# A change to a kernel

A Trainium2 kernel in Tile for eight cores. Each change is traced through the code before it is run; then its result is given, and at the end why.

## The kernel

This version passes the check below. Parts that the changes do not touch are left out, as marked.

~~~python
import math
from concourse import mybir
import concourse.bass as bass
AF = mybir.ActivationFunctionType
OP = mybir.AluOpType
AX = mybir.AxisListType
F32 = mybir.dt.float32
F32R = mybir.dt.float32r
BF16 = mybir.dt.bfloat16
RG = [list(range(8))]
LNEXP = "natural_log_exp_and_others"
SIGM = "sigmoid_and_others"
GELU = "gelu_and_others"
N_ITER = 10
CN = 256
def input_shard_spec():
    return {"L0_attn_x": (("core_a", "core_b", "hbm"), None, None)}
def kernel(tc, ins, outs):
    nc = tc.nc
    with nc.allow_low_precision(reason="bf16 data path with fp32 accumulation"):
        with tc.manual_schedule(engines={mybir.EngineType.Activation}):
            _kernel(nc, tc, ins, outs)
def _kernel(nc, tc, ins, outs):
    V, S, G, T = nc.vector, nc.scalar, nc.gpsimd, nc.tensor
    out = outs[0]
    cpool_cm = tc.sbuf_pool(name="const", bufs=1)
    cp = cpool_cm.__enter__()
# ... lines 28 to 30 left out
    lp = l0_cm.__enter__()
    ps_cm = tc.psum_pool(name="ps0", bufs=1)
    ps = ps_cm.__enter__()
    def bank(name, tag, bufs, shape=(128, 2, CN), dt=F32):
        return ps.tile(list(shape), dt, name=name, tag=tag, bufs=bufs)
    def setup_bank(name, shape, dt=F32):
        return ps.tile(list(shape), dt, name=name, tag="g", bufs=3)
    xt_tok = lp.tile([128, 4, 256], BF16, name="xt_tok")
    nc.sync.dma_start(out=xt_tok[:], in_=ins["L0_attn_x"][0].rearrange("(t p) d -> p t d", p=128))
    cwr = lp.tile([6, 512], BF16, name="cwr")
    nc.scalar.dma_start(out=cwr[:], in_=ins["L0_attn_conv_w"][:, :, :].flatten().rearrange("(r q) -> r q", q=512))
    rows = lp.tile([128, 128], BF16, name="rows")
# ... lines 43 to 52 left out
    NR = r0
    wraw = {}
    for l in range(3):
        for n in ("wr", "wi", "wo"):
            t = lp.tile([128, 2, 256], BF16, name=f"raw_{n}{l}")
            nc.sync.dma_start(out=t[:], in_=ins[f"L0_attn_{n}_w"][l].rearrange("(t p) i -> p t i", p=128))
            wraw[n, l] = t
    wg = cp.tile([128, 2, 8], BF16, name="wg")
    nc.sync.dma_start(out=wg[:], in_=ins["L0_ffn_Wg"][:, :].rearrange("(t p) e -> p t e", p=128))
    w1a = wap.tile([128, 8, 2, 512], BF16, name="w1a")
    w2a = wap.tile([128, 8, 4, 256], BF16, name="w2a")
    wqkv = {}
    for n in ("q", "k", "v"):
        t = cp.tile([128, 2, 256], BF16, name=f"w{n}")
        nc.sync.dma_start(out=t[:], in_=ins[f"L1_attn_W{n}"][:, :].rearrange("(t p) i -> p t i", p=128))
        wqkv[n] = t
    rel = lp.tile([128, 4, 16], BF16, name="rel")
# ... lines 70 to 72 left out
    gb_row = cp.tile([1, 2, 256], BF16, name="gb_row")
    nc.sync.dma_start(out=gb_row[:, 0, :], in_=ins["L1_attn_gamma"][:].rearrange("(o d) -> o d", o=1))
    nc.sync.dma_start(out=gb_row[:, 1, :], in_=ins["L1_attn_beta"][:].rearrange("(o d) -> o d", o=1))
    rtw = cp.tile([128, 2, 16], BF16, name="rtw")
    nc.sync.dma_start(out=rtw[:], in_=ins["L1_ffn_router_w"][:, :].rearrange("(t p) e -> p t e", p=128))
    rtb = cp.tile([1, 16], BF16, name="rtb")
    nc.sync.dma_start(out=rtb[:], in_=ins["L1_ffn_router_b"][:].rearrange("(o d) -> o d", o=1))
    b1r = cp.tile([64, 128], BF16, name="b1r")
    nc.sync.dma_start(out=b1r[:], in_=ins["L1_ffn_b1"][:, :].flatten().rearrange("(r p) -> r p", p=128))
    b2r = cp.tile([128, 256], BF16, name="b2r")
# ... lines 83 to 88 left out
    ident = cp.tile([128, 128], F32, name="ident")
    G.memset(ident[:], 0.0)
    G.affine_select(out=ident[:], in_=ident[:], compare_op=OP.not_equal, fill=1.0, base=0,
                    pattern=[[-1, 128]], channel_multiplier=1)
    identb = cp.tile([128, 128], BF16, name="identb")
    V.tensor_copy(identb[:], ident[:])
    identr = lp.tile([128, 128], F32R, name="identr")
    V.tensor_copy(identr[:], ident[:])
    cst = cp.tile([128, 8], F32, name="cst")
    for i, v in enumerate((1e-6, 1e-12, 1e-5, -80.0, 1e-3)):
        G.memset(cst[:, i:i + 1], v)
    c_eps6, c_eps12, c_eps5, c_m80, c_eps3 = (cst[:, i:i + 1] for i in range(5))
    xs = lp.tile([128, 2, 516], F32R, name="xs0", tag="xs", bufs=2)
    xT = lp.tile([128, 2, 512], F32, name="xT")
# ... lines 103 to 106 left out
    cw = cp.tile([128, 4, 6], F32, name="cw")
    V.tensor_copy(cw[:], cwp[:, :, 0:6])
    diag = lp.tile([128, 24, 128], F32R, name="diag")
    def mk_diag(l, eng):
        for k in range(4):
            for d in range(2):
                eng.tensor_scalar(diag[:, (l * 4 + k) * 2 + d, :], ident[:], cw[:, k, l * 2 + d:l * 2 + d + 1], None, OP.mult)
    xps = []
    for d in range(2):
        pt = setup_bank(f"xp{d}", (128, 512), BF16)
# ... lines 117 to 119 left out
        xps.append(pt)
    mk_diag(0, V)
    rowsr = lp.tile([128, 128], F32R, name="rowsr")
    V.tensor_copy(rowsr[:], rows[:])
    wT = {}
    def mk_wT(l, n, eng):
        t = lp.tile([128, 2, 256], F32R, name=f"T_{n}{l}")
        pt = setup_bank(f"wtp_{n}{l}", (128, 2, 256), BF16)
        for it in range(2):
            for ot in range(2):
                T.transpose(pt[:, it, ot * 128:(ot + 1) * 128], wraw[n, l][:, ot, it * 128:(it + 1) * 128], identb[:])
        if eng is S:
            S.copy(t[:], pt[:])
        else:
            V.tensor_copy(t[:], pt[:])
        wT[n, l] = t
    mk_wT(0, "wr", V)
    mk_wT(0, "wi", S)
    vp = setup_bank("vp", (128, 128), BF16)
    T.transpose(vp[:, :NR], rows[0:NR, :], identb[0:NR, 0:NR])
    vec = cp.tile([128, NR], F32, name="vec")
    V.tensor_copy(vec[:], vp[:, :NR])
    o = voff["L0_attn_log_a"]
    c8 = cp.tile([128, 6], F32, name="c8")
    S.activation(c8[:], vec[:, o:o + 6], AF.Sigmoid)
    V.tensor_single_scalar(c8[:], c8[:], 1e-19, op=OP.max)
    S.preload_act_table_set(LNEXP)
    S.activation(c8[:], c8[:], AF.Ln)
    V.tensor_single_scalar(c8[:], c8[:], 8.0, op=OP.mult)
    S.preload_act_table_set(SIGM)
    onw = voff["L0_attn_norm_w"]
    ow = voff["L0_attn_norm_out_w"]
    ones_d = cp.tile([128, 128], F32R, name="ones_d")
    onesf = cp.tile([128, 128], F32, name="onesf")
    onesb = cp.tile([128, 128], BF16, name="onesb")
    w2n = lp.tile([128, 2, 128], F32R, name="w2n")
    eps_d = lp.tile([128, 128], F32R, name="eps_d")
    nwo = cp.tile([128, 2], F32, name="nwo")
    def setup_rms():
        G.memset(onesf[:], 1.0 / 256)
        G.tensor_copy(ones_d[:], onesf[:])
        G.memset(onesb[:], 1.0)
        nw2 = cp.tile([128, 2], F32, name="nw2")
        V.tensor_tensor(nw2[:], vec[:, onw + 4:onw + 6], vec[:, onw + 4:onw + 6], OP.mult)
        V.tensor_tensor(nwo[:], vec[:, onw + 4:onw + 6], vec[:, ow:ow + 2], OP.mult)
        for d in range(2):
            G.tensor_scalar(w2n[:, d, :], onesf[:], nw2[:, d:d + 1], None, OP.mult)
        G.tensor_scalar(eps_d[:], onesf[:], 1e-6, None, OP.mult)
    def bias_mm(dst, i):
        T.matmul(dst, lhsT=rowsr[:], rhs=identr[:, i:i + 1].to_broadcast([128, CN]), start=True, stop=False)
    st_ = {}
    def stage_conv(l, c, xs):
        xc = bank(f"xc{l}{c}", "xc", 2)
        for d in range(2):
            bias_mm(xc[:, d, :], voff["L0_attn_conv_b"] + l * 2 + d)
            for k in range(4):
                T.matmul(xc[:, d, :], lhsT=diag[:, (l * 4 + k) * 2 + d, :], rhs=xs[:, d, 1 + k + c * CN:1 + k + c * CN + CN],
                         start=False, stop=(k == 3))
        st_["xc", l, c] = xc
    def stage_a(l, c):
        xc = st_["xc", l, c]
        xcr = lp.tile([128, 2, CN], F32R, name=f"xcr{l}{c}", tag="xcr", bufs=2)
        S.copy(xcr[:], xc[:])
        g = []
        for n, key in (("wr", "L0_attn_wr_b"), ("wi", "L0_attn_wi_b")):
            p = bank(f"{n}{l}{c}", "g", 3)
            for m in range(2):
                bias_mm(p[:, m, :], voff[key] + l * 2 + m)
                for k in range(2):
                    T.matmul(p[:, m, :], lhsT=wT[n, l][:, k, m * 128:(m + 1) * 128], rhs=xcr[:, k, :], start=False, stop=(k == 1))
            r = lp.tile([128, 2, CN], F32, name=f"s{n}{l}{c}", tag="s" + n, bufs=2)
            S.activation(r[:], p[:], AF.Sigmoid)
            g.append(r)
        r, gi = g
        if c == 0:
            L = lp.tile([128, 2, 513], F32, name=f"L{l}", tag="L", bufs=1)
            G.memset(L[:, :, 0:1], 0.0)
            st_["L", l] = L
        L = st_["L", l]
        o0 = c * CN
        for d in range(2):
            V.tensor_scalar(r[:, d, :], r[:, d, :], c8[:, l * 2 + d:l * 2 + d + 1], math.log(1e-7), OP.mult, OP.max)
            V.tensor_tensor_scan(L[:, d, 1 + o0:1 + o0 + CN], r[:, d, :], c_m80.to_broadcast([128, CN]),
                                 L[:, d, o0:o0 + 1], OP.add, OP.max)
        df = lp.tile([128, 2, CN], F32, name=f"df{l}{c}", tag="df", bufs=2)
        V.tensor_tensor(df[:], L[:, :, 1 + o0:1 + o0 + CN], L[:, :, o0:o0 + CN], OP.subtract)
        V.tensor_tensor(gi[:], gi[:], xc[:], OP.mult)
        st_["a", l, c] = (r, gi, df)
    def stage_b1(l, c):
        r, gi, df = st_["a", l, c]
        S.activation(r[:], r[:], AF.Exp, scale=2.0)
        V.tensor_scalar(r[:], r[:], 1.0, -1e-6, OP.subtract, OP.min)
        S.activation(df[:], df[:], AF.Exp)
        S.activation(r[:], r[:], AF.Ln, scale=-1.0)
        S.activation(r[:], r[:], AF.Exp, scale=0.5)
        V.tensor_tensor(gi[:], gi[:], r[:], OP.mult)
        if c == 0:
            st_["h", l] = lp.tile([128, 2, 512], F32R, name=f"h{l}", tag="h", bufs=1)
        h = st_["h", l]
        o0 = c * CN
        for d in range(2):
            init = 0.0 if c == 0 else h[:, d, o0 - 1:o0].bitcast(F32)
            V.tensor_tensor_scan(h[:, d, o0:o0 + CN], df[:, d, :], gi[:, d, :], init, OP.mult, OP.add)
        y = bank(f"y{l}{c}", "y", 2)
        for m in range(2):
            for k in range(2):
                T.matmul(y[:, m, :], lhsT=wT["wo", l][:, k, m * 128:(m + 1) * 128], rhs=h[:, k, o0:o0 + CN], start=(k == 0), stop=(k == 1))
        st_["y", l, c] = y
    def stage_b2(l, c):
        y = st_["y", l, c]
        sq = lp.tile([128, 2, CN], F32R, name=f"sq{l}{c}", tag="sq", bufs=2)
        S.activation(sq[:], y[:], AF.Square)
        ms = bank(f"ms{l}{c}", "ms", 1, shape=(128, CN))
        if l < 2:
            for m in range(2):
                T.matmul(ms[:], lhsT=ones_d[:], rhs=sq[:, m, :], start=(m == 0), stop=(m == 1))
        else:
            for m in range(2):
                T.matmul(ms[:], lhsT=w2n[:, m, :], rhs=sq[:, m, :], start=(m == 0), stop=False)
            for m in range(2):
                T.matmul(ms[:], lhsT=eps_d[:], rhs=sq[:, m, :], start=False, stop=(m == 1))
        r = lp.tile([128, CN], F32, name=f"rstd{l}{c}", tag="rstd", bufs=2)
        S.activation(r[:], ms[:], AF.Ln, bias=c_eps6 if l < 2 else c_eps12)
        S.activation(r[:], r[:], AF.Exp, scale=-0.5)
        if l < 2:
            if c == 0:
                st_["xs", l + 1] = lp.tile([128, 2, 516], F32R, name=f"xs{l + 1}", tag="xs", bufs=2)
                G.memset(st_["xs", l + 1][:, :, 0:4].bitcast(F32), 0.0)
            xs = st_["xs", l + 1]
            for d in range(2):
                V.scalar_tensor_tensor(xs[:, d, 4 + c * CN:4 + (c + 1) * CN], y[:, d, :],
                                       vec[:, onw + l * 2 + d:onw + l * 2 + d + 1], r[:], OP.mult, OP.mult)
            stage_conv(l + 1, c, xs)
        else:
            st_["r", c] = r
    for c in range(2):
        stage_conv(0, c, xs)
    for l in range(3):
        for c in range(2):
            stage_a(l, c)
        if l == 0:
            for d in range(2):
                V.tensor_copy(xT[:, d, :], xs[:, d, 4:516].bitcast(F32))
            mk_wT(0, "wo", V)
            setup_rms()
            mk_diag(1, G)
            mk_diag(2, G)
        S.preload_act_table_set(LNEXP)
        for c in range(2):
            stage_b1(l, c)
        if l < 2:
            for n in ("wr", "wi", "wo"):
                mk_wT(l + 1, n, V)
        for c in range(2):
            stage_b2(l, c)
        if l < 2:
            S.preload_act_table_set(SIGM)
        if l == 0:
            b1p = setup_bank("b1p", (128, 64), BF16)
            T.transpose(b1p[:], b1r[:], identb[0:64, 0:64])
            b1 = cp.tile([128, 64], F32, name="b1")
            V.tensor_copy(b1[:], b1p[:])
            gbp = setup_bank("gbp", (128, 512))
            T.matmul(gbp[:], lhsT=onesb[0:1, :], rhs=gb_row[:].rearrange("o t d -> o (t d)"), start=True, stop=True)
            gbt = cp.tile([128, 2, 256], F32, name="gbt")
            V.tensor_copy(gbt[:], gbp[:].rearrange("p (t d) -> p t d", t=2))
            wpad = {}
            for n in ("q", "k"):
                t = cp.tile([128, 2, 16, 32], BF16, name=f"wpad{n}")
                G.memset(t[:], 0.0)
                G.tensor_copy(t[:, :, :, 0:16], wqkv[n][:].rearrange("p t (h c) -> p t h c", c=16))
                wpad[n] = t
            relr = lp.tile([128, 4, 16], BF16, name="relr")
            G.tensor_copy(relr[:], rel[:, :, ::-1])
            rT = setup_bank("rT", (16, 512), BF16)
            for t in range(4):
                T.transpose(rT[:, t * 128:(t + 1) * 128], relr[:, t, :], identb[:])
            vext = lp.tile([16, 1056], BF16, name="vext")
            V.memset(vext[:, 1023:1056], 0.0)
            V.tensor_copy(vext[:, 512:1023], rT[:, 0:511][:, ::-1])
            V.tensor_copy(vext[:, 0:512], rT[:, 510:511].to_broadcast([16, 512]))
            vscr = nc.dram_tensor("vscr", [16, 1056], BF16)
            nc.gpsimd.dma_start(out=vscr[:, :], in_=vext[:])
            wb = cp.tile([128, 4, 992], BF16, name="wb")
            for kt in range(4):
                nc.gpsimd.dma_start(out=wb[:, kt, :], in_=bass.AP(vscr, 4 * kt * 1056 + 31, [[1056, 4], [-1, 32], [1, 992]]))
            kones = cp.tile([128, 1], F32, name="kones")
            V.tensor_tensor(kones[:], ident[:, 16:17], ident[:, 48:49], OP.add)
            V.tensor_tensor(kones[:], kones[:], ident[:, 80:81], OP.add)
            V.tensor_tensor(kones[:], kones[:], ident[:, 112:113], OP.add)
            blk = cp.tile([128, 4, 16], BF16, name="blk")
            G.memset(blk[:], 0.0)
            for j in range(4):
                G.memset(blk[j * 32:(j + 1) * 32].rearrange("p g h -> p (g h)")[:, j::20], 1.0)
            sel = cp.tile([128, 4, 128], BF16, name="sel")
            G.tensor_copy(sel[:], identb[:, 0:4].unsqueeze(2).to_broadcast([128, 4, 128]))
            cT = cp.tile([128, 512], BF16, name="cT")
            G.memset(cT[:], 0.0)
            mod_i = lp.tile([128, 128], mybir.dt.int32, name="mod_i")
            G.iota(mod_i[:], pattern=[[1, 128]], base=128, channel_multiplier=-1)
            V.tensor_single_scalar(mod_i[:], mod_i[:], 7, op=OP.bitwise_and)
            same = cp.tile([128, 128], BF16, name="same")
            samef = lp.tile([128, 128], F32, name="samef")
            V.tensor_copy(samef[:], mod_i[:])
            V.tensor_single_scalar(same[:], samef[:], 0.0, op=OP.is_equal)
            jrow = cp.tile([128, N_ITER + 1, 3], F32, name="jrow")
            for it in range(N_ITER + 1):
                for j in range(3):
                    G.memset(jrow[:, it, j:j + 1], (j + 1) * 4.0 ** -(it + 1))
            wgf = cp.tile([128, 2, 8], F32, name="wgf")
            V.tensor_copy(wgf[:], wg[:])
    x1 = cp.tile([128, 2, 512], F32, name="x1")
    x1b = cp.tile([128, 2, 512], BF16, name="x1b")
    def perm_out(ap, c):
        v_ = ap.rearrange("p d (qb qa) -> p d qa qb", qb=16)[:, :, c * 16:(c + 1) * 16, ::-1]
        return v_
    def perm_in(ap):
        return ap.rearrange("p d (qa qb) -> p d qa qb", qb=16)
    for c in range(2):
        y, r = st_["y", 2, c], st_["r", c]
        v = lp.tile([128, 2, CN], F32, name=f"v1{c}", tag="swr", bufs=2)
        vsq = lp.tile([128, 2, CN], F32R, name=f"v1sq{c}", tag="sq", bufs=2)
# ... lines 342 to 345 left out
        mm = bank(f"mm{c}", "g", 3)
        for d in range(2):
            T.matmul(mm[:, 0, :], lhsT=onesf[:], rhs=v[:, d, :], start=(d == 0), stop=(d == 1))
        for d in range(2):
            T.matmul(mm[:, 1, :], lhsT=ones_d[:], rhs=vsq[:, d, :], start=(d == 0), stop=(d == 1))
        var = lp.tile([128, CN], F32, name=f"var1{c}", tag="var", bufs=2)
        S.activation(var[:], mm[:, 0, :], AF.Square)
        V.tensor_tensor(var[:], mm[:, 1, :], var[:], OP.subtract)
        S.activation(var[:], var[:], AF.Ln, bias=c_eps5)
        S.activation(var[:], var[:], AF.Exp, scale=-0.5)
        V.tensor_tensor(v[:], v[:], mm[:, 0, :].unsqueeze(1).to_broadcast([128, 2, CN]), OP.subtract)
        rb = var[:].rearrange("p (qa qb) -> p qa qb", qb=16).unsqueeze(1).to_broadcast([128, 2, 16, 16])
        for d in range(2):
            V.tensor_tensor(perm_out(x1[:], c)[:, d], perm_in(v[:])[:, d], rb[:, d], OP.mult)
    for d in range(2):
        V.tensor_copy(x1b[:, d, :], x1[:, d, :])
# ... lines 362 to 365 left out
    w1b = wp.tile([128, 16, 2, 512], BF16, name="w1b")
    w2b = wp.tile([128, 16, 4, 256], BF16, name="w2b")
    m0_cm = tc.sbuf_pool(name="m0", bufs=1)
    mp = m0_cm.__enter__()
    p0_cm = tc.psum_pool(name="ps1", bufs=1, reuse_waits="tile")
    p0 = p0_cm.__enter__()
    def small(name, shape, dt=F32):
        return p0.tile(list(shape), dt, name=name, tag="s", bufs=2)
    def big(name, shape):
        return p0.tile(list(shape), F32, name=name, tag="b", bufs=3)
# ... lines 376 to 379 left out
    sm = mp.tile([128, 4, 4], F32, name="sm")
    pr = mp.tile([128, 4, 8], F32, name="pr")
    pw = mp.tile([128, 4, 8], F32, name="pw")
# ... lines 383 to 390 left out
    allp = mp.tile([128, 8, 32], F32, name="allp")
# ... lines 392 to 395 left out
    pT = mp.tile([128, 256], F32, name="pT")
# ... lines 397 to 401 left out
    lo = mp.tile([128, 1], F32, name="lo")
    V.memset(lo[:], 0.0)
    thr = mp.tile([128, 3], F32, name="thr")
    V.tensor_copy(thr[:], jrow[:, 0, :])
    base = mp.tile([128, 3], F32, name="base")
    V.tensor_copy(base[:], jrow[:, 1, :])
    junk = mp.tile([128, 256], BF16, name="junk")
    junk3 = mp.tile([128, 3], F32, name="junk3")
    cnt = mp.tile([128, 3], BF16, name="cnt")
    nn = mp.tile([128, 1], F32, name="nn")
    for it in range(N_ITER):
# ... lines 413 to 423 left out
    thb = mp.tile([128, 128], F32, name="thb")
# ... lines 425 to 427 left out
    gt = mp.tile([128, 4, 8], F32, name="gt")
    pm = mp.tile([128, 4, 8], F32, name="pm")
# ... lines 430 to 437 left out
    gtb = mp.tile([128, 4, 8], F32, name="gtb")
    V.tensor_tensor(gtb[:], gt[:], pm[:], OP.mult)
    Y = mp.tile([128, 8, 4, 256], BF16, name="Y")
    def ffn1(e):
        hm = mp.tile([128, 4, 512], BF16, name=f"hm{e}", tag="hm", bufs=3)
        for f2 in range(2):
            p = big(f"h{e}{f2}", (128, 2, 512))
            for f in range(2):
                for k in range(2):
                    T.matmul(p[:, f, :], lhsT=w1a[:, e, k, (f2 * 2 + f) * 128:(f2 * 2 + f + 1) * 128], rhs=x1b[:, k, :],
                             start=(k == 0), stop=(k == 1))
            S.activation(hm[:, f2 * 2:f2 * 2 + 2, :], p[:], AF.Gelu)
        return hm
    def ffn2(e, hm):
        p = big(f"y{e}", (128, 4, 256))
        for t in range(4):
            for f in range(4):
                T.matmul(p[:, t, :], lhsT=hm[:, f, t * 128:(t + 1) * 128], rhs=w2a[:, e, f, :], start=(f == 0), stop=(f == 3))
        S.copy(Y[:, e], p[:])
# ... lines 457 to 464 left out
    for e in range(16):
        nc.sync.dma_start(out=w1b[:, e], in_=ins["L1_ffn_w1"][e].rearrange("(t p) f -> p t f", p=128))
        nc.sync.dma_start(out=w2b[:, e], in_=ins["L1_ffn_w2"][e].rearrange("(t p) d -> p t d", p=128))
    x2t = cp.tile([128, 4, 256], BF16, name="x2t")
    x2 = cp.tile([128, 2, 512], BF16, name="x2")
    dg = mp.tile([128, 4, 8, 128], BF16, name="dg")
    st = mp.tile([128, 4, 6], F32, name="st0")
    mv = mp.tile([128, 4, 2], F32, name="mv0")
    rs = mp.tile([128, 4, 1], F32, name="rs0")
# ... lines 474 to 486 left out
    def ln2(t):
        V.bn_stats(st[:, t, :], acc[:, t, :])
        V.bn_aggr(mv[:, t, :], st[:, t, :])
        S.activation(rs[:, t, :], mv[:, t, 1:2], AF.Ln, bias=c_eps5)
        S.activation(rs[:, t, :], rs[:, t, :], AF.Exp, scale=-0.5)
        V.tensor_scalar(x2t[:, t, :], acc[:, t, :], mv[:, t, 0:1], rs[:, t, 0:1], OP.subtract, OP.mult)
    def tr2(t):
        p = p0.tile([128, 256], BF16, name=f"x2p{t}", tag="s", bufs=2)
        for d in range(2):
            T.transpose(p[:, d * 128:(d + 1) * 128], x2t[:, t, d * 128:(d + 1) * 128], identb[:])
        S.copy(x2[:, :, t * 128:(t + 1) * 128], p[:].rearrange("p (d q) -> p d q", d=2))
# ... lines 498 to 509 left out
    def one(name, shape, dt=F32):
        return p1.tile(list(shape), dt, name=name, tag="o", bufs=2)
    def two(name, shape=(128, 2, 512), dt=F32):
        return p1.tile(list(shape), dt, name=name, tag="st", bufs=3)
    Q = ap.tile([128, 4, 512], BF16, name="Q")
    K = ap.tile([128, 4, 512], BF16, name="K")
    nq = two("nq", (16, 2, 512))
    for g in range(4):
# ... lines 518 to 524 left out
        sq = ap.tile([128, 2, 512], BF16, name=f"sqk{g}", tag="sqk", bufs=2)
# ... lines 526 to 529 left out
    nm = ap.tile([16, 4], F32, name="nm")
    V.tensor_reduce(nm[:, 0:2], nq[:], axis=AX.X, op=OP.max)
    V.tensor_tensor(nm[:, 2:3], nm[:, 0:1], nm[:, 1:2], OP.mult)
    nmb = ap.tile([16, 1], BF16, name="nmb")
# ... lines 534 to 536 left out
    flag = ap.tile([1, 1], mybir.dt.int32, name="flag")
    V.tensor_copy(flag[:], fp[:])
    Vt = ap.tile([128, 4, 16, 17], BF16, name="Vt")
# ... lines 540 to 545 left out
    xb = ap.tile([128, 4, 256], F32, name="xb")
# ... lines 547 to 549 left out
    with tc.If(safe < 16):
        mpad = ap.tile([128, 4, 128], BF16, name="mpad")
        mx = ap.tile([128, 4, 4], F32, name="mx")
# ... lines 553 to 565 left out
    oo = ap.tile([128, 4, 256], F32, name="oo")
    ob = ap.tile([128, 4, 256], F32, name="ob")
    def scores(g):
        P = [ap.tile([128, 2, 4, 512], BF16, name=f"P{g}{jp}", tag="P", bufs=4) for jp in range(2)]
        for k in range(4):
            for jp in range(2):
                p = two(f"st{g}{jp}{k}")
                for jj in range(2):
                    j = jp * 2 + jj
                    T.matmul(p[:, jj, :], lhsT=K[j * 32:j * 32 + 17, g, k * 128:(k + 1) * 128], rhs=Q[j * 32:j * 32 + 17, g, :],
                             start=True, stop=True, tile_position=(j * 32, 0))
                S.activation(P[jp][:, :, k, :], p[:], AF.Exp, scale=1.0 / 16)
        return P
    def bias_part(g):
        p = one(f"ob{g}", (128, 4, 4, 16))
        for t in range(4):
            for j in range(4):
                c0 = t * 128 + 32 * (g * 4 + j)
                for k in range(4):
                    T.matmul(p[:, t, j, :], lhsT=wb[:, k, c0:c0 + 128], rhs=Vt[:, k, g * 4 + j, 0:16], start=(k == 0), stop=(k == 3))
        V.tensor_copy(ob[:, :, g * 64:(g + 1) * 64].rearrange("p t (j c) -> p t j c", c=16), p[:])
    def pv(g, P):
# ... lines 588 to 593 left out
        rc = ap.tile([128, 4, 4], F32, name=f"rc{g}", tag="rc", bufs=2)
# ... lines 595 to 599 left out
    P = scores(0)
    for g in range(4):
# ... lines 602 to 604 left out
        P = nP
    st = ap.tile([128, 4, 6], F32, name="st")
    mv = ap.tile([128, 4, 2], F32, name="mv")
    rs = ap.tile([128, 4, 1], F32, name="rs")
    x3 = ap.tile([128, 4, 256], BF16, name="x3")
    x3T = cp.tile([128, 2, 512], BF16, name="x3T")
    def stats(src, t, eps_ap):
        V.bn_stats(st[:, t, :], src)
        V.bn_aggr(mv[:, t, :], st[:, t, :])
        S.activation(rs[:, t, :], mv[:, t, 1:2], AF.Ln, bias=eps_ap)
        S.activation(rs[:, t, :], rs[:, t, :], AF.Exp, scale=-0.5)
    def ln_a(t):
        stats(oo[:, t, :], t, c_eps3)
        V.scalar_tensor_tensor(oo[:, t, :], oo[:, t, :], mv[:, t, 0:1], gbt[:, 0, :], OP.subtract, OP.mult)
        V.scalar_tensor_tensor(oo[:, t, :], oo[:, t, :], rs[:, t, 0:1], xb[:, t, :], OP.mult, OP.add)
    def ln_b(t):
        stats(oo[:, t, :], t, c_eps5)
        V.tensor_scalar(x3[:, t, :], oo[:, t, :], mv[:, t, 0:1], rs[:, t, 0:1], OP.subtract, OP.mult)
    def tr3(t):
        p = one(f"x3t{t}", (128, 256), BF16)
        for d in range(2):
            T.transpose(p[:, d * 128:(d + 1) * 128], x3[:, t, d * 128:(d + 1) * 128], identb[:])
        S.copy(x3T[:, :, t * 128:(t + 1) * 128], p[:].rearrange("p (d q) -> p d q", d=2))
# ... lines 628 to 645 left out
    def aux(name, shape, dt=F32):
        return p2.tile(list(shape), dt, name=name, tag="x", bufs=2)
# ... lines 648 to 652 left out
    l1 = ep.tile([128, 4, 16], F32, name="l1")
    m8 = ep.tile([128, 4, 8], F32, name="m8")
    for t in range(4):
        V.max(m8[:, t, :], lg[:, t, :])
    ge = ep.tile([128, 4, 16], F32, name="ge")
# ... lines 658 to 661 left out
    s4 = ep.tile([128, 2, 4], F32, name="s4")
    V.tensor_reduce(s4[:, 0, :], l1[:], axis=AX.X, op=OP.add)
    V.reciprocal(s4[:, 1, :], s4[:, 0, :])
    cmb = ep.tile([128, 4, 16], BF16, name="cmb")
# ... lines 666 to 670 left out
    gb = ep.tile([128, 16, 512], BF16, name="gb")
    cscr = nc.dram_tensor("cscr", [16, 512], BF16)
# ... lines 673 to 675 left out
    mine = ep.tile([128, 4, 256], BF16, name="mine")
    every = ep.tile([128, 4, 8, 256], BF16, name="every")
    st = ep.tile([128, 4, 6], F32, name="st1")
    mv = ep.tile([128, 4, 2], F32, name="mv1")
    rs = ep.tile([128, 4, 1], F32, name="rs1")
    mhalf = ep.tile([128, 1], F32, name="mhalf")
# ... lines 682 to 684 left out
    with tc.collective(replica_groups=RG, shared_outs=[every[:]], sems=4) as cc:
        sems = cc.sems
        for c in range(2):
            cs = slice(c * 256, (c + 1) * 256)
            oacc = p2.tile([128, 2, 256], F32, name=f"oa{c}", tag="oa", bufs=2)
# ... lines 690 to 695 left out
            def up(e):
# ... lines 697 to 700 left out
                hm = ep.tile([128, 4, 256], BF16, name=f"hm{c}_{e}", tag="hm", bufs=4)
                for f2 in range(2):
                    p = p2.tile([128, 2, 256], F32, name=f"hh{c}_{e}{f2}", tag="hh", bufs=4)
# ... lines 704 to 712 left out
            def down(e, hm):
                for tt in range(2):
                    for f in range(4):
                        T.matmul(oacc[:, tt, :], lhsT=hm[:, f, tt * 128:(tt + 1) * 128], rhs=w2b[:, e, f, :],
                                 start=False, stop=(e == 15 and f == 3), skip_group_check=True)
# ... lines 718 to 738 left out
    p2_cm.__exit__(None, None, None)
# ... lines 740 to 743 left out
~~~

## The check

Each version is built for the chip and then run in the instruction-level simulator with its race detector on. The run must end, and the outputs must be finite and agree with the reference within bounds. A version can fail by a data race, a semaphore race, a deadlock, NaN or inf, wrong values, a read of memory that it has not written, or a refusal by the build. The simulator fills memory that was never written with NaN and refuses most reads of bytes that still belong to an earlier tile. Tile gives a tile its slot at its first write; tiles of one tag take their slots in the order in which the code first writes them, while other ready work may be reordered; a deadlock over slots is found when the kernel is built.

## Change 1, to the kernel above

~~~diff
--- before.py
+++ after.py
@@ -9,7 +9,7 @@
 BF16 = mybir.dt.bfloat16
 RG = [list(range(8))]
 LNEXP = "natural_log_exp_and_others"
-SIGM = "sigmoid_and_others"
+TANH = "exp_and_others"
 GELU = "gelu_and_others"
 N_ITER = 10
 CN = 256
@@ -18,8 +18,7 @@
 def kernel(tc, ins, outs):
     nc = tc.nc
     with nc.allow_low_precision(reason="bf16 data path with fp32 accumulation"):
-        with tc.manual_schedule(engines={mybir.EngineType.Activation}):
-            _kernel(nc, tc, ins, outs)
+        _kernel(nc, tc, ins, outs)
 def _kernel(nc, tc, ins, outs):
     V, S, G, T = nc.vector, nc.scalar, nc.gpsimd, nc.tensor
     out = outs[0]
@@ -31,6 +30,9 @@
     lp = l0_cm.__enter__()
     ps_cm = tc.psum_pool(name="ps0", bufs=1)
     ps = ps_cm.__enter__()
+    ACT_, DVE_ = mybir.EngineType.Activation, mybir.EngineType.DVE
+    order_cm = tc.manual_schedule(engines={ACT_, DVE_})
+    order_cm.__enter__()
     def bank(name, tag, bufs, shape=(128, 2, CN), dt=F32):
         return ps.tile(list(shape), dt, name=name, tag=tag, bufs=bufs)
     def setup_bank(name, shape, dt=F32):
@@ -66,7 +68,7 @@
         t = cp.tile([128, 2, 256], BF16, name=f"w{n}")
         nc.sync.dma_start(out=t[:], in_=ins[f"L1_attn_W{n}"][:, :].rearrange("(t p) i -> p t i", p=128))
         wqkv[n] = t
-    rel = lp.tile([128, 4, 16], BF16, name="rel")
+    rel = cp.tile([128, 4, 16], BF16, name="rel")
     V.memset(rel[:], 0.0)
     nc.sync.dma_start(out=rel[:, 0:3, :], in_=ins["L1_attn_rel_table"][0:384, :].rearrange("(t p) h -> p t h", p=128))
     nc.sync.dma_start(out=rel[0:127, 3, :], in_=ins["L1_attn_rel_table"][384:511, :])
@@ -95,9 +97,14 @@
     identr = lp.tile([128, 128], F32R, name="identr")
     V.tensor_copy(identr[:], ident[:])
     cst = cp.tile([128, 8], F32, name="cst")
-    for i, v in enumerate((1e-6, 1e-12, 1e-5, -80.0, 1e-3)):
+    for i, v in enumerate((1e-6, 1e-12, 1e-5, math.log(0.5), 1e-3)):
         G.memset(cst[:, i:i + 1], v)
-    c_eps6, c_eps12, c_eps5, c_m80, c_eps3 = (cst[:, i:i + 1] for i in range(5))
+    c_eps6, c_eps12, c_eps5, c_lnh, c_eps3 = (cst[:, i:i + 1] for i in range(5))
+    iot_i = lp.tile([128, 512], mybir.dt.int32, name="iot_i")
+    G.iota(iot_i[:], pattern=[[1, 512]], base=1, channel_multiplier=0)
+    iot = lp.tile([128, 512], F32, name="iot")
+    G.tensor_copy(iot[:], iot_i[:])
+    S.preload_act_table_set(LNEXP)
     xs = lp.tile([128, 2, 516], F32R, name="xs0", tag="xs", bufs=2)
     xT = lp.tile([128, 2, 512], F32, name="xT")
     V.memset(xs[:, :, 0:4].bitcast(F32), 0.0)
@@ -111,16 +118,13 @@
         for k in range(4):
             for d in range(2):
                 eng.tensor_scalar(diag[:, (l * 4 + k) * 2 + d, :], ident[:], cw[:, k, l * 2 + d:l * 2 + d + 1], None, OP.mult)
-    xps = []
     for d in range(2):
         pt = setup_bank(f"xp{d}", (128, 512), BF16)
         for t in range(4):
             T.transpose(pt[:, t * 128:(t + 1) * 128], xt_tok[:, t, d * 128:(d + 1) * 128], identb[:])
         S.copy(xs[:, d, 4:516], pt[:])
-        xps.append(pt)
+        G.tensor_copy(xT[:, d, :], xs[:, d, 4:516].bitcast(F32))
     mk_diag(0, V)
-    rowsr = lp.tile([128, 128], F32R, name="rowsr")
-    V.tensor_copy(rowsr[:], rows[:])
     wT = {}
     def mk_wT(l, n, eng):
         t = lp.tile([128, 2, 256], F32R, name=f"T_{n}{l}")
@@ -133,42 +137,63 @@
         else:
             V.tensor_copy(t[:], pt[:])
         wT[n, l] = t
-    mk_wT(0, "wr", V)
-    mk_wT(0, "wi", S)
     vp = setup_bank("vp", (128, 128), BF16)
     T.transpose(vp[:, :NR], rows[0:NR, :], identb[0:NR, 0:NR])
     vec = cp.tile([128, NR], F32, name="vec")
     V.tensor_copy(vec[:], vp[:, :NR])
+    rowsr = lp.tile([128, 128], F32R, name="rowsr")
+    V.tensor_copy(rowsr[:], rows[:])
     o = voff["L0_attn_log_a"]
+    la = vec[:, o:o + 6]
+    c4 = cp.tile([128, 6], F32, name="c4")
+    c4b = cp.tile([128, 6], F32, name="c4b")
     c8 = cp.tile([128, 6], F32, name="c8")
-    S.activation(c8[:], vec[:, o:o + 6], AF.Sigmoid)
-    V.tensor_single_scalar(c8[:], c8[:], 1e-19, op=OP.max)
-    S.preload_act_table_set(LNEXP)
-    S.activation(c8[:], c8[:], AF.Ln)
-    V.tensor_single_scalar(c8[:], c8[:], 8.0, op=OP.mult)
-    S.preload_act_table_set(SIGM)
+    nc4 = cp.tile([128, 6], F32, name="nc4")
+    rfl = cp.tile([128, 6], F32, name="rfl")
+    V.tensor_single_scalar(c4[:], la, -1.0, op=OP.mult)
+    V.tensor_tensor(c4b[:], la, c4[:], OP.min)
+    V.tensor_single_scalar(c4[:], c4[:], 0.0, op=OP.max)
+    S.activation(c4b[:], c4b[:], AF.Exp)
+    S.activation(c4b[:], c4b[:], AF.Ln, bias=1.0)
+    S.preload_act_table_set(TANH)
+    mk_wT(0, "wi", S)
+    mk_wT(0, "wr", V)
+    V.tensor_tensor(nc4[:], c4[:], c4b[:], OP.add)
+    V.tensor_scalar(nc4[:], nc4[:], 4.0, 1e-12, OP.mult, OP.max)
+    V.tensor_single_scalar(c4[:], nc4[:], -1.0, op=OP.mult)
+    V.tensor_single_scalar(c8[:], c4[:], 2.0, op=OP.mult)
+    V.reciprocal(rfl[:], c4[:])
+    V.tensor_scalar(rfl[:], rfl[:], math.log(1e-7), -1.0, OP.mult, OP.add)
     onw = voff["L0_attn_norm_w"]
     ow = voff["L0_attn_norm_out_w"]
+    mk_wT(0, "wo", V)
+    mk_wT(1, "wr", V)
+    mk_wT(1, "wi", V)
+    clampT = lp.tile([128, 6, 512], F32, name="clampT")
+    def mk_clamp(i):
+        G.tensor_scalar(clampT[:, i, :], iot[:], nc4[:, i:i + 1], -80.0, OP.mult, OP.add)
+    mk_clamp(0)
+    mk_clamp(1)
     ones_d = cp.tile([128, 128], F32R, name="ones_d")
     onesf = cp.tile([128, 128], F32, name="onesf")
     onesb = cp.tile([128, 128], BF16, name="onesb")
     w2n = lp.tile([128, 2, 128], F32R, name="w2n")
     eps_d = lp.tile([128, 128], F32R, name="eps_d")
     nwo = cp.tile([128, 2], F32, name="nwo")
+    G.memset(onesf[:], 1.0 / 256)
+    G.tensor_copy(ones_d[:], onesf[:])
+    G.memset(onesb[:], 1.0)
     def setup_rms():
-        G.memset(onesf[:], 1.0 / 256)
-        G.tensor_copy(ones_d[:], onesf[:])
-        G.memset(onesb[:], 1.0)
         nw2 = cp.tile([128, 2], F32, name="nw2")
-        V.tensor_tensor(nw2[:], vec[:, onw + 4:onw + 6], vec[:, onw + 4:onw + 6], OP.mult)
-        V.tensor_tensor(nwo[:], vec[:, onw + 4:onw + 6], vec[:, ow:ow + 2], OP.mult)
+        G.tensor_tensor(nw2[:], vec[:, onw + 4:onw + 6], vec[:, onw + 4:onw + 6], OP.mult)
+        G.tensor_tensor(nwo[:], vec[:, onw + 4:onw + 6], vec[:, ow:ow + 2], OP.mult)
         for d in range(2):
             G.tensor_scalar(w2n[:, d, :], onesf[:], nw2[:, d:d + 1], None, OP.mult)
         G.tensor_scalar(eps_d[:], onesf[:], 1e-6, None, OP.mult)
     def bias_mm(dst, i):
         T.matmul(dst, lhsT=rowsr[:], rhs=identr[:, i:i + 1].to_broadcast([128, CN]), start=True, stop=False)
     st_ = {}
-    def stage_conv(l, c, xs):
+    def conv(l, c, xs):
         xc = bank(f"xc{l}{c}", "xc", 2)
         for d in range(2):
             bias_mm(xc[:, d, :], voff["L0_attn_conv_b"] + l * 2 + d)
@@ -176,11 +201,15 @@
                 T.matmul(xc[:, d, :], lhsT=diag[:, (l * 4 + k) * 2 + d, :], rhs=xs[:, d, 1 + k + c * CN:1 + k + c * CN + CN],
                          start=False, stop=(k == 3))
         st_["xc", l, c] = xc
-    def stage_a(l, c):
-        xc = st_["xc", l, c]
+    def evac(l, c, eng):
         xcr = lp.tile([128, 2, CN], F32R, name=f"xcr{l}{c}", tag="xcr", bufs=2)
-        S.copy(xcr[:], xc[:])
-        g = []
+        if eng is S:
+            S.copy(xcr[:], st_["xc", l, c][:])
+        else:
+            V.tensor_copy(xcr[:], st_["xc", l, c][:])
+        st_["xcr", l, c] = xcr
+    def gates(l, c):
+        xcr = st_["xcr", l, c]
         for n, key in (("wr", "L0_attn_wr_b"), ("wi", "L0_attn_wi_b")):
             p = bank(f"{n}{l}{c}", "g", 3)
             for m in range(2):
@@ -188,9 +217,16 @@
                 for k in range(2):
                     T.matmul(p[:, m, :], lhsT=wT[n, l][:, k, m * 128:(m + 1) * 128], rhs=xcr[:, k, :], start=False, stop=(k == 1))
             r = lp.tile([128, 2, CN], F32, name=f"s{n}{l}{c}", tag="s" + n, bufs=2)
-            S.activation(r[:], p[:], AF.Sigmoid)
-            g.append(r)
-        r, gi = g
+            S.activation(r[:], p[:], AF.Tanh, scale=0.5)
+            st_[n, l, c] = r
+    def decay2(l, c):
+        a2 = lp.tile([128, 2, CN], F32, name=f"a2{l}{c}", tag="a2", bufs=2)
+        for d in range(2):
+            ci = l * 2 + d
+            S.activation(a2[:, d, :], st_["wr", l, c][:, d, :], AF.Exp, scale=c8[:, ci:ci + 1], bias=c8[:, ci:ci + 1])
+        st_["a2", l, c] = a2
+    def log_scan(l, c):
+        u = lp.tile([128, 2, CN], F32, name=f"u{l}{c}", tag="u", bufs=2)
         if c == 0:
             L = lp.tile([128, 2, 513], F32, name=f"L{l}", tag="L", bufs=1)
             G.memset(L[:, :, 0:1], 0.0)
@@ -198,34 +234,46 @@
         L = st_["L", l]
         o0 = c * CN
         for d in range(2):
-            V.tensor_scalar(r[:, d, :], r[:, d, :], c8[:, l * 2 + d:l * 2 + d + 1], math.log(1e-7), OP.mult, OP.max)
-            V.tensor_tensor_scan(L[:, d, 1 + o0:1 + o0 + CN], r[:, d, :], c_m80.to_broadcast([128, CN]),
-                                 L[:, d, o0:o0 + 1], OP.add, OP.max)
-        df = lp.tile([128, 2, CN], F32, name=f"df{l}{c}", tag="df", bufs=2)
-        V.tensor_tensor(df[:], L[:, :, 1 + o0:1 + o0 + CN], L[:, :, o0:o0 + CN], OP.subtract)
-        V.tensor_tensor(gi[:], gi[:], xc[:], OP.mult)
-        st_["a", l, c] = (r, gi, df)
-    def stage_b1(l, c):
-        r, gi, df = st_["a", l, c]
-        S.activation(r[:], r[:], AF.Exp, scale=2.0)
-        V.tensor_scalar(r[:], r[:], 1.0, -1e-6, OP.subtract, OP.min)
-        S.activation(df[:], df[:], AF.Exp)
-        S.activation(r[:], r[:], AF.Ln, scale=-1.0)
-        S.activation(r[:], r[:], AF.Exp, scale=0.5)
-        V.tensor_tensor(gi[:], gi[:], r[:], OP.mult)
+            ci = l * 2 + d
+            V.tensor_scalar(u[:, d, :], st_["wr", l, c][:, d, :], rfl[:, ci:ci + 1], c4[:, ci:ci + 1], OP.min, OP.mult)
+            V.tensor_tensor_scan(L[:, d, 1 + o0:1 + o0 + CN], u[:, d, :], clampT[:, ci, o0:o0 + CN],
+                                 0.0 if c == 0 else L[:, d, o0:o0 + 1], OP.add, OP.max)
+        G.tensor_tensor(u[:], L[:, :, 1 + o0:1 + o0 + CN], L[:, :, o0:o0 + CN], OP.subtract)
+        st_["u", l, c] = u
+    def clip(l, c):
+        a2 = st_["a2", l, c]
+        V.tensor_scalar(a2[:], a2[:], 1.0, -1e-6, OP.subtract, OP.min)
+    def gated(l, c):
+        V.scalar_tensor_tensor(st_["wi", l, c][:], st_["wi", l, c][:], 1.0, st_["xc", l, c][:], OP.add, OP.mult)
+    def root(l, c):
+        a2 = st_["a2", l, c]
+        S.activation(a2[:], a2[:], AF.Ln, scale=-1.0)
+        S.activation(a2[:], a2[:], AF.Exp, scale=0.5, bias=c_lnh)
+    def decay1(l, c):
+        u = st_["u", l, c]
+        for d in range(2):
+            ci = l * 2 + d
+            S.activation(u[:, d, :], u[:, d, :], AF.Exp, bias=c4[:, ci:ci + 1])
+    def product(l, c):
+        gi = st_["wi", l, c]
+        V.tensor_tensor(gi[:], gi[:], st_["a2", l, c][:], OP.mult)
+    def scan(l, c):
         if c == 0:
             st_["h", l] = lp.tile([128, 2, 512], F32R, name=f"h{l}", tag="h", bufs=1)
         h = st_["h", l]
         o0 = c * CN
         for d in range(2):
             init = 0.0 if c == 0 else h[:, d, o0 - 1:o0].bitcast(F32)
-            V.tensor_tensor_scan(h[:, d, o0:o0 + CN], df[:, d, :], gi[:, d, :], init, OP.mult, OP.add)
+            V.tensor_tensor_scan(h[:, d, o0:o0 + CN], st_["u", l, c][:, d, :], st_["wi", l, c][:, d, :], init, OP.mult, OP.add)
+    def out_proj(l, c):
+        h = st_["h", l]
+        o0 = c * CN
         y = bank(f"y{l}{c}", "y", 2)
         for m in range(2):
             for k in range(2):
                 T.matmul(y[:, m, :], lhsT=wT["wo", l][:, k, m * 128:(m + 1) * 128], rhs=h[:, k, o0:o0 + CN], start=(k == 0), stop=(k == 1))
         st_["y", l, c] = y
-    def stage_b2(l, c):
+    def rms(l, c):
         y = st_["y", l, c]
         sq = lp.tile([128, 2, CN], F32R, name=f"sq{l}{c}", tag="sq", bufs=2)
         S.activation(sq[:], y[:], AF.Square)
@@ -241,93 +289,80 @@
         r = lp.tile([128, CN], F32, name=f"rstd{l}{c}", tag="rstd", bufs=2)
         S.activation(r[:], ms[:], AF.Ln, bias=c_eps6 if l < 2 else c_eps12)
         S.activation(r[:], r[:], AF.Exp, scale=-0.5)
-        if l < 2:
-            if c == 0:
-                st_["xs", l + 1] = lp.tile([128, 2, 516], F32R, name=f"xs{l + 1}", tag="xs", bufs=2)
-                G.memset(st_["xs", l + 1][:, :, 0:4].bitcast(F32), 0.0)
-            xs = st_["xs", l + 1]
-            for d in range(2):
-                V.scalar_tensor_tensor(xs[:, d, 4 + c * CN:4 + (c + 1) * CN], y[:, d, :],
-                                       vec[:, onw + l * 2 + d:onw + l * 2 + d + 1], r[:], OP.mult, OP.mult)
-            stage_conv(l + 1, c, xs)
-        else:
-            st_["r", c] = r
-    for c in range(2):
-        stage_conv(0, c, xs)
+        st_["r", l, c] = r
+    def normed(l, c):
+        if c == 0:
+            st_["xs", l + 1] = lp.tile([128, 2, 516], F32R, name=f"xs{l + 1}", tag="xs", bufs=2)
+            G.memset(st_["xs", l + 1][:, :, 0:4].bitcast(F32), 0.0)
+        for d in range(2):
+            V.scalar_tensor_tensor(st_["xs", l + 1][:, d, 4 + c * CN:4 + (c + 1) * CN], st_["y", l, c][:, d, :],
+                                   vec[:, onw + l * 2 + d:onw + l * 2 + d + 1], st_["r", l, c][:], OP.mult, OP.mult)
+    wgf = cp.tile([128, 2, 8], F32, name="wgf")
+    def consts_a():
+        mk_wT(2, "wi", V)
+    def consts_b():
+        mod_i = lp.tile([128, 128], mybir.dt.int32, name="mod_i")
+        G.iota(mod_i[:], pattern=[[1, 128]], base=128, channel_multiplier=-1)
+        V.tensor_single_scalar(mod_i[:], mod_i[:], 7, op=OP.bitwise_and)
+        same = cp.tile([128, 128], BF16, name="same")
+        samef = lp.tile([128, 128], F32, name="samef")
+        V.tensor_copy(samef[:], mod_i[:])
+        V.tensor_single_scalar(same[:], samef[:], 0.0, op=OP.is_equal)
+        jrow = cp.tile([128, N_ITER + 1, 3], F32, name="jrow")
+        for it in range(N_ITER + 1):
+            for j in range(3):
+                G.memset(jrow[:, it, j:j + 1], (j + 1) * 4.0 ** -(it + 1))
+        st_["sc"] = (same, jrow)
+        V.tensor_copy(wgf[:], wg[:])
+        mk_wT(2, "wo", V)
+    conv(0, 0, xs)
+    conv(0, 1, xs)
+    evac(0, 0, S)
     for l in range(3):
-        for c in range(2):
-            stage_a(l, c)
+        gates(l, 0)
+        decay2(l, 0)
+        log_scan(l, 0)
+        evac(l, 1, S)
+        gates(l, 1)
+        decay2(l, 1)
+        S.preload_act_table_set(LNEXP)
+        clip(l, 0)
+        gated(l, 0)
+        log_scan(l, 1)
+        root(l, 0)
+        clip(l, 1)
+        decay1(l, 0)
+        product(l, 0)
+        root(l, 1)
+        scan(l, 0)
+        gated(l, 1)
+        decay1(l, 1)
+        out_proj(l, 0)
+        product(l, 1)
+        scan(l, 1)
+        out_proj(l, 1)
+        rms(l, 0)
         if l == 0:
-            for d in range(2):
-                V.tensor_copy(xT[:, d, :], xs[:, d, 4:516].bitcast(F32))
-            mk_wT(0, "wo", V)
             setup_rms()
             mk_diag(1, G)
+            for i in range(2, 6):
+                mk_clamp(i)
             mk_diag(2, G)
-        S.preload_act_table_set(LNEXP)
-        for c in range(2):
-            stage_b1(l, c)
         if l < 2:
-            for n in ("wr", "wi", "wo"):
-                mk_wT(l + 1, n, V)
-        for c in range(2):
-            stage_b2(l, c)
+            normed(l, 0)
+            conv(l + 1, 0, st_["xs", l + 1])
+        rms(l, 1)
         if l < 2:
-            S.preload_act_table_set(SIGM)
-        if l == 0:
-            b1p = setup_bank("b1p", (128, 64), BF16)
-            T.transpose(b1p[:], b1r[:], identb[0:64, 0:64])
-            b1 = cp.tile([128, 64], F32, name="b1")
-            V.tensor_copy(b1[:], b1p[:])
-            gbp = setup_bank("gbp", (128, 512))
-            T.matmul(gbp[:], lhsT=onesb[0:1, :], rhs=gb_row[:].rearrange("o t d -> o (t d)"), start=True, stop=True)
-            gbt = cp.tile([128, 2, 256], F32, name="gbt")
-            V.tensor_copy(gbt[:], gbp[:].rearrange("p (t d) -> p t d", t=2))
-            wpad = {}
-            for n in ("q", "k"):
-                t = cp.tile([128, 2, 16, 32], BF16, name=f"wpad{n}")
-                G.memset(t[:], 0.0)
-                G.tensor_copy(t[:, :, :, 0:16], wqkv[n][:].rearrange("p t (h c) -> p t h c", c=16))
-                wpad[n] = t
-            relr = lp.tile([128, 4, 16], BF16, name="relr")
-            G.tensor_copy(relr[:], rel[:, :, ::-1])
-            rT = setup_bank("rT", (16, 512), BF16)
-            for t in range(4):
-                T.transpose(rT[:, t * 128:(t + 1) * 128], relr[:, t, :], identb[:])
-            vext = lp.tile([16, 1056], BF16, name="vext")
-            V.memset(vext[:, 1023:1056], 0.0)
-            V.tensor_copy(vext[:, 512:1023], rT[:, 0:511][:, ::-1])
-            V.tensor_copy(vext[:, 0:512], rT[:, 510:511].to_broadcast([16, 512]))
-            vscr = nc.dram_tensor("vscr", [16, 1056], BF16)
-            nc.gpsimd.dma_start(out=vscr[:, :], in_=vext[:])
-            wb = cp.tile([128, 4, 992], BF16, name="wb")
-            for kt in range(4):
-                nc.gpsimd.dma_start(out=wb[:, kt, :], in_=bass.AP(vscr, 4 * kt * 1056 + 31, [[1056, 4], [-1, 32], [1, 992]]))
-            kones = cp.tile([128, 1], F32, name="kones")
-            V.tensor_tensor(kones[:], ident[:, 16:17], ident[:, 48:49], OP.add)
-            V.tensor_tensor(kones[:], kones[:], ident[:, 80:81], OP.add)
-            V.tensor_tensor(kones[:], kones[:], ident[:, 112:113], OP.add)
-            blk = cp.tile([128, 4, 16], BF16, name="blk")
-            G.memset(blk[:], 0.0)
-            for j in range(4):
-                G.memset(blk[j * 32:(j + 1) * 32].rearrange("p g h -> p (g h)")[:, j::20], 1.0)
-            sel = cp.tile([128, 4, 128], BF16, name="sel")
-            G.tensor_copy(sel[:], identb[:, 0:4].unsqueeze(2).to_broadcast([128, 4, 128]))
-            cT = cp.tile([128, 512], BF16, name="cT")
-            G.memset(cT[:], 0.0)
-            mod_i = lp.tile([128, 128], mybir.dt.int32, name="mod_i")
-            G.iota(mod_i[:], pattern=[[1, 128]], base=128, channel_multiplier=-1)
-            V.tensor_single_scalar(mod_i[:], mod_i[:], 7, op=OP.bitwise_and)
-            same = cp.tile([128, 128], BF16, name="same")
-            samef = lp.tile([128, 128], F32, name="samef")
-            V.tensor_copy(samef[:], mod_i[:])
-            V.tensor_single_scalar(same[:], samef[:], 0.0, op=OP.is_equal)
-            jrow = cp.tile([128, N_ITER + 1, 3], F32, name="jrow")
-            for it in range(N_ITER + 1):
-                for j in range(3):
-                    G.memset(jrow[:, it, j:j + 1], (j + 1) * 4.0 ** -(it + 1))
-            wgf = cp.tile([128, 2, 8], F32, name="wgf")
-            V.tensor_copy(wgf[:], wg[:])
+            normed(l, 1)
+            conv(l + 1, 1, st_["xs", l + 1])
+            S.preload_act_table_set(TANH)
+            evac(l + 1, 0, V)
+            if l == 0:
+                mk_wT(1, "wo", V)
+                mk_wT(2, "wr", V)
+                consts_a()
+            else:
+                consts_b()
     x1 = cp.tile([128, 2, 512], F32, name="x1")
     x1b = cp.tile([128, 2, 512], BF16, name="x1b")
     def perm_out(ap, c):
@@ -335,8 +370,9 @@
         return v_
     def perm_in(ap):
         return ap.rearrange("p d (qa qb) -> p d qa qb", qb=16)
+    vv, mms, vrs = [], [], []
     for c in range(2):
-        y, r = st_["y", 2, c], st_["r", c]
+        y, r = st_["y", 2, c], st_["r", 2, c]
         v = lp.tile([128, 2, CN], F32, name=f"v1{c}", tag="swr", bufs=2)
         vsq = lp.tile([128, 2, CN], F32R, name=f"v1sq{c}", tag="sq", bufs=2)
         for d in range(2):
@@ -345,20 +381,30 @@
         S.activation(vsq[:], v[:], AF.Square)
         mm = bank(f"mm{c}", "g", 3)
         for d in range(2):
-            T.matmul(mm[:, 0, :], lhsT=onesf[:], rhs=v[:, d, :], start=(d == 0), stop=(d == 1))
+            T.matmul(mm[:, 0, :], lhsT=ones_d[:], rhs=v[:, d, :].bitcast(F32R), start=(d == 0), stop=(d == 1))
         for d in range(2):
             T.matmul(mm[:, 1, :], lhsT=ones_d[:], rhs=vsq[:, d, :], start=(d == 0), stop=(d == 1))
+        vv.append(v)
+        mms.append(mm)
+    for c in range(2):
+        v, mm = vv[c], mms[c]
         var = lp.tile([128, CN], F32, name=f"var1{c}", tag="var", bufs=2)
         S.activation(var[:], mm[:, 0, :], AF.Square)
+        V.tensor_tensor(v[:], v[:], mm[:, 0, :].unsqueeze(1).to_broadcast([128, 2, CN]), OP.subtract)
         V.tensor_tensor(var[:], mm[:, 1, :], var[:], OP.subtract)
         S.activation(var[:], var[:], AF.Ln, bias=c_eps5)
         S.activation(var[:], var[:], AF.Exp, scale=-0.5)
-        V.tensor_tensor(v[:], v[:], mm[:, 0, :].unsqueeze(1).to_broadcast([128, 2, CN]), OP.subtract)
-        rb = var[:].rearrange("p (qa qb) -> p qa qb", qb=16).unsqueeze(1).to_broadcast([128, 2, 16, 16])
-        for d in range(2):
-            V.tensor_tensor(perm_out(x1[:], c)[:, d], perm_in(v[:])[:, d], rb[:, d], OP.mult)
-    for d in range(2):
-        V.tensor_copy(x1b[:, d, :], x1[:, d, :])
+        vrs.append(var)
+    for c in range(2):
+        v = vv[c]
+        rb = vrs[c][:].rearrange("p (qa qb) -> p qa qb", qb=16)
+        for d in range(2):
+            V.tensor_tensor(perm_out(x1[:], c)[:, d], perm_in(v[:])[:, d], rb, OP.mult)
+    S.copy(x1b[:, 0, :], x1[:, 0, :])
+    V.tensor_copy(x1b[:, 1, :], x1[:, 1, :])
+    order_cm.__exit__(None, None, None)
+    order_cm = tc.manual_schedule(engines={ACT_})
+    order_cm.__enter__()
     l0_cm.__exit__(None, None, None)
     ps_cm.__exit__(None, None, None)
     wb_cm = tc.sbuf_pool(name="wb1", bufs=1)
@@ -393,6 +439,7 @@
         (recv,) = cc.sems
         inc = cc.remote_dma_broadcast_einops(allp[:], pw[:].rearrange("p t e -> p (t e)"), remote_sem=recv, repeat="R p f -> S p R f")
         cc.wait_inc(recv, inc, acquire=[allp[:]])
+    same, jrow = st_["sc"]
     pT = mp.tile([128, 256], F32, name="pT")
     pTp = small("pTp", (128, 256))
     for i in range(2):
@@ -462,6 +509,46 @@
             ffn2(e - 1, prev)
         prev = hm
     ffn2(7, prev)
+    b1p = small("b1p", (128, 64), BF16)
+    T.transpose(b1p[:], b1r[:], identb[0:64, 0:64])
+    b1 = cp.tile([128, 64], F32, name="b1")
+    V.tensor_copy(b1[:], b1p[:])
+    gbp = small("gbp", (128, 512))
+    T.matmul(gbp[:], lhsT=onesb[0:1, :], rhs=gb_row[:].rearrange("o t d -> o (t d)"), start=True, stop=True)
+    gbt = cp.tile([128, 2, 256], F32, name="gbt")
+    V.tensor_copy(gbt[:], gbp[:].rearrange("p (t d) -> p t d", t=2))
+    wpad = {}
+    for n in ("q", "k"):
+        t = cp.tile([128, 2, 16, 32], BF16, name=f"wpad{n}")
+        G.memset(t[:], 0.0)
+        G.tensor_copy(t[:, :, :, 0:16], wqkv[n][:].rearrange("p t (h c) -> p t h c", c=16))
+        wpad[n] = t
+    relr = mp.tile([128, 4, 16], BF16, name="relr")
+    G.tensor_copy(relr[:], rel[:, :, ::-1])
+    rT = small("rT", (16, 512), BF16)
+    for t in range(4):
+        T.transpose(rT[:, t * 128:(t + 1) * 128], relr[:, t, :], identb[:])
+    vext = mp.tile([16, 1056], BF16, name="vext")
+    V.memset(vext[:, 1023:1056], 0.0)
+    V.tensor_copy(vext[:, 512:1023], rT[:, 0:511][:, ::-1])
+    V.tensor_copy(vext[:, 0:512], rT[:, 510:511].to_broadcast([16, 512]))
+    vscr = nc.dram_tensor("vscr", [16, 1056], BF16)
+    nc.gpsimd.dma_start(out=vscr[:, :], in_=vext[:])
+    wb = cp.tile([128, 4, 992], BF16, name="wb")
+    for kt in range(4):
+        nc.gpsimd.dma_start(out=wb[:, kt, :], in_=bass.AP(vscr, 4 * kt * 1056 + 31, [[1056, 4], [-1, 32], [1, 992]]))
+    kones = cp.tile([128, 1], F32, name="kones")
+    V.tensor_tensor(kones[:], ident[:, 16:17], ident[:, 48:49], OP.add)
+    V.tensor_tensor(kones[:], kones[:], ident[:, 80:81], OP.add)
+    V.tensor_tensor(kones[:], kones[:], ident[:, 112:113], OP.add)
+    blk = cp.tile([128, 4, 16], BF16, name="blk")
+    G.memset(blk[:], 0.0)
+    for j in range(4):
+        G.memset(blk[j * 32:(j + 1) * 32].rearrange("p g h -> p (g h)")[:, j::20], 1.0)
+    sel = cp.tile([128, 4, 128], BF16, name="sel")
+    G.tensor_copy(sel[:], identb[:, 0:4].unsqueeze(2).to_broadcast([128, 4, 128]))
+    cT = cp.tile([128, 512], BF16, name="cT")
+    G.memset(cT[:], 0.0)
     for e in range(16):
         nc.sync.dma_start(out=w1b[:, e], in_=ins["L1_ffn_w1"][e].rearrange("(t p) f -> p t f", p=128))
         nc.sync.dma_start(out=w2b[:, e], in_=ins["L1_ffn_w2"][e].rearrange("(t p) d -> p t d", p=128))
@@ -736,6 +823,7 @@
                 for j in range(4):
                     eng = nc.sync if (j % 2 == 0 or c == 0) else nc.scalar
                     eng.dma_start(out=ov[15 - (4 * t + j)], in_=every[j * 32:(j + 1) * 32, t])
+    order_cm.__exit__(None, None, None)
     p2_cm.__exit__(None, None, None)
     e1_cm.__exit__(None, None, None)
     wb_cm.__exit__(None, None, None)
~~~

### Trace

1. Hunks in order.
- SIGM becomes TANH = "exp_and_others". The ACT-only schedule becomes ACT+DVE up to the copies into `x1b` and ACT afterwards.
- `rel` moves from `lp` to `cp`. `cst` column 3 becomes ln 0.5. `iot_i` and `iot` are new (2 KiB each). An early LNEXP load is added.
- `xT` is now copied by `G`; `xps` goes.
- The decay constants `c4, c4b, c8, nc4, rfl` are built from softplus. `clampT` [128,6,512] F32 (12 KiB) is new.
- The stages split into `evac` … `normed`, with tags xcr, swr, swi, a2, u, L, h, sq, rstd, xs and PSUM tags xc 2, g 3, y 2, ms 1.
- `same`, `jrow` and `wgf` move to `consts_b` and `wgf`'s early tile; `same, jrow` come back through `st_["sc"]`.
- The final layer norm is split into three loops, with `v` bitcast to F32R in one matmul. `x1b` is copied half by `S`.
- `b1`, `gbt`, `wpad`, `wb`, `blk`, `sel`, `cT` and `kones` are built after `ffn2(7, prev)` with `small` banks and `mp` tiles.

2. Decay constants. With x = la, `c4` = -x, `c4b` = min(x, -x) = -|x|, and then `c4` = max(-x, 0). ACT turns `c4b` into ln(1+exp(-|x|)). Their sum is softplus(-x) = -ln sigmoid(x). So `nc4` = 4·softplus, `c4` = 4·ln sigmoid(x) and `c8` = 8·ln sigmoid(x), which is the old `c8`. The max with 1e-12 keeps `V.reciprocal(rfl[:], c4[:])` finite, at magnitude 1e12 at most. `bias=1.0` is a literal; the Trainium skill says ACTIVATE takes scale and bias as immediates or per-partition operands.

3. Gates. sigmoid(p) = (1+tanh(p/2))/2, so ln a = c4(1+t). `decay2` gives exp(c8·t + c8) = a². `clip` gives min(a²-1, -1e-6). `root` gives exp(0.5·ln(1-a²) + ln 0.5) = ½·sqrt(1-a²). `gated` gives (t+1)·xc, so the product restores sigmoid·xc·sqrt. It has one PSUM input (`xc`), which VectorE allows. The old floor ln(1e-7) is lost in `a2`, but there it only turns about 1e-14 into a smaller number before 1 is subtracted.

4. Does the shifted scan keep the -80 clamp? `u` = min(t, rfl)·c4 with rfl = 16.1/|c4| - 1, which is the old floor less c4. After n steps L' = L - n·c4, so L ≥ -80 becomes L' ≥ -80 + n·nc4. `iot` holds 1 to 512 (`base=1`). At position 0, n = 1; chunk 1 slices `o0:o0+CN` = 256..511, holding n = 257..512. Chunk 0 writes L columns 1..256; chunk 1 starts from column 256. Column 0 is still read by the Pool subtraction and is written by `G.memset(L[:, :, 0:1], 0.0)`. `decay1` adds c4 back. The algebra is the same.

5. Are the clamps there in time? Layer 0 needs ci 0 and 1: `mk_clamp(0)`, `mk_clamp(1)` precede the loop. Layers 1 and 2 need 2..5, made under `if l == 0` before layer 1's scan is written. Every `wT`: wr0, wi0, wo0, wr1, wi1 before the loop; wo1, wr2, wi2 after layer 0; wo2 in `consts_b` after layer 1. `wo1` is first used in `out_proj(1,0)`, `wo2` in `out_proj(2,0)`. `w2n` and `eps_d` are written by `setup_rms` at l=0 and used at l=2. `ones_d` now comes before `rms(0,0)`.

6. Can the two fixed orders block each other? ACT at layer l: tanh wr, tanh wi, decay2(0), evac(1), gates(1), decay2(1), root(0), decay1(0), root(1), decay1(1), rms(0), rms(1). DVE: log_scan(0), clip(0), gated(0), log_scan(1), clip(1), product(0), scan(0), gated(1), product(1), scan(1), normed(0), normed(1), evac(next 0). root(0) needs clip(0), which needs only decay2(0). root(1) needs clip(1), ahead of product(0). product(0) needs root(0). scan(0) needs decay1(0), which needs only Pool's subtraction after log_scan(0). rms(0) needs scan(0). normed(0) needs rms(0). Every edge points backward. In setup, DVE `nc4` waits for ACT's Ln, which waits for DVE's earlier `c4b`; ACT's `wi` copy waits only for PE. No cycle.

7. Slots. PSUM is 3+2+2+1 = 8 banks. xc(l+1,0) takes the bank freed by gated(l,0); xc(l+1,1) the one freed by gated(l,1); both come before those convs. y(l+1,0) follows normed(l,0). ms(l,1) waits for ACT's Ln of ms(l,0), which precedes it. In tag g, setup tiles are freed in the same order as DVE and ACT copy them; wr(1,0) waits only for weight copies that DVE reaches after evac(1,0). xs2 reuses xs0, whose last readers are conv(0,*) and Pool's `xT` copy. v10 takes an "swr" slot freed by log_scan(2,0). r(2,0) and r(2,1) occupy both rstd slots until read.

8. Table sets: decay2's Exp and the gates' Tanh run under exp_and_others, which holds both; Ln and Exp run under natural_log_exp_and_others. Pool reads no PSUM: `xT`, `u`, `clampT` and `nw2` have SBUF operands only.

9. Final norm. ACT order is Square0, Ln0, Exp0, Square1; DVE's var0 subtraction needs only Square0. `rb` and `perm_in(v)[:, d]` are both [128,16,16]. `rhs=v[:, d, :].bitcast(F32R)` reads an F32 tile as F32R beside `ones_d` F32R, so the operand dtypes match. Does the build demand that the producer round to F32R? The lines that write `v` before this matmul are left out and the Trainium skill does not say. The printed zero columns of `xs` are written as F32 and feed F32R matmuls, but zero is exact, so that settles little. Numerically only a mean over 256 values is touched.

10. Moved setup. `b1r`, `gb_row`, `wqkv` and `identb` are in `cp`; `rel` was moved there, so it outlives `lp`. `relr` and `vext` lie in `mp`, which is still open because `dg` is allocated after. `gbp` is 512×4 = 2048 bytes, one bank; tag s 2 + tag b 3×2 = 8 banks. `same` and `jrow` are unpacked before `thr` reads `jrow`. Uses of `sel`, `blk` or `cT` in left-out lines before the new place cannot be seen; the printed uses of `wb`, `b1r` and `gbt` come later. The write and reads of `vscr` keep their order on the same tensor.

11. Space grows by about 16 KiB in `lp`, which closes before `w1b` and `w2b` open; no total can be formed from the printed lines.

12. Weighing: no printed line gives a fault. The riskiest new access is the F32R view of `v`, a possible refusal by the build; its matching operand dtypes close it as far as the lines go. The riskiest ordering, ACT against DVE, is closed by step 6, where every edge points backward. The forecast is a pass, with refusal the main alternative.

Verdict before the run: it passes the check (chance of passing: 60 in 100).

### Result

The version was refused by the build.

~~~text
[INTERNAL_ERROR] [NCC_INLA001] Unhandled exception with message: === BIR verification failed ===
Reason: Instruction output is consumed by FP32r matmult I-811 but is not rounded to FP32r
Instruction: I-806
Opcode: TensorScalarPtr
Instruction Source: (TensorScalarPtr: I-806)Source Kernel "test_kernel:timed_kernel"File "kernel.py",line 379
~~~

## Why change 1 failed

Another version passed the same check. Against the failing version:

~~~diff
--- before.py
+++ after.py
@@ -381,7 +381,7 @@
         S.activation(vsq[:], v[:], AF.Square)
         mm = bank(f"mm{c}", "g", 3)
         for d in range(2):
-            T.matmul(mm[:, 0, :], lhsT=ones_d[:], rhs=v[:, d, :].bitcast(F32R), start=(d == 0), stop=(d == 1))
+            T.matmul(mm[:, 0, :], lhsT=onesf[:], rhs=v[:, d, :], start=(d == 0), stop=(d == 1))
         for d in range(2):
             T.matmul(mm[:, 1, :], lhsT=ones_d[:], rhs=vsq[:, d, :], start=(d == 0), stop=(d == 1))
         vv.append(v)
~~~

The message gives the deciding rule: a computed value that an FP32r matmul consumes must be rounded to FP32r by the instruction that produces it. The Trainium skill pages state no such rule.

Change 1 breaks it with `rhs=v[:, d, :].bitcast(F32R)` beside `lhsT=ones_d[:]`. The tile is declared `v = lp.tile([128, 2, CN], F32, name=f"v1{c}", tag="swr", bufs=2)`, so an instruction that writes it as declared leaves plain F32, not a value rounded to FP32r. The bitcast only relabels those bytes and rounds nothing. The verifier names I-806, a TensorScalarPtr whose output is not rounded to FP32r, as consumed by the matmul I-811, and stops. The text of I-806 is left out, but by the hunk headers line 379 is the first line of the `for d in range(2):` loop that follows the tiles `v` and `vsq`, and the `v` matmul is the only place where the change makes an F32R matmul operand from an F32 tile.

The second matmul, on `vsq`, is accepted because that tile is F32R and ACT's Square writes it so.

The repair restores `lhsT=onesf[:], rhs=v[:, d, :]`. Both operands are then F32, and no FP32r matmul reads `v`. This cures the fault instead of silencing the check, at the price of a plain F32 matmul for the mean.

On a chip. The build refuses this version, so no program exists and nothing reaches a chip.

The trace in hindsight. Step 9 reached the exact operand and asked the right question, "Does the build demand that the producer round to F32R?", but left it unanswered. Step 12 then let "its matching operand dtypes close it". Equal dtypes on the two operands say nothing about the instruction that wrote the bytes.

The declaration of `v` as F32 was printed, which made a plain F32 writer likely even with that line missing. The kernel's habit was printed too: `V.tensor_copy(identr[:], ident[:])`, `V.tensor_copy(rowsr[:], rows[:])` and `G.tensor_copy(ones_d[:], onesf[:])` make rounded copies, and the earlier code paired `onesf` with `v` but `ones_d` with `vsq`. The other printed bitcasts of computed data go from F32R to F32. The one F32 write under F32R matmuls is the zero fill of `xs`, which step 9 rightly called weak evidence.

Step 11's 16 KiB omits the new `a2` tag, 4 KiB; less the departed `rel`, `relr` and `vext`, growth is 18112 bytes.

To carry over. When a change turns a matmul operand into F32R by `bitcast`, find the dtype in which the producing instruction writes that tile: the build wants a computed value rounded to FP32r by its producer, and agreement between the matmul's two operands does not show it.
